# A change to a kernel

A Trainium2 kernel in raw Bass. Each change is traced through the code before it is run; then its result is given, and at the end why.

## The inputs

From the reference program:

~~~python
kernel_name = 'mk_gnn_ffn_d1_gnn_r32_c3d6ba'
~~~

The reference program's inputs, by name, type and shape:

~~~text
x: float32 [3125, 256]
src: int32 [53125]
dst: int32 [53125]
edge_attr_64: float32 [53125, 64]
node_vec1: float32 [3125, 1]
L0_gnn_W_self: float32 [256, 256]
L0_gnn_W_func: float32 [256, 256]
L0_gnn_W_att: float32 [1, 576]
L0_ffn_router_w: float32 [8, 256]
L0_ffn_w1: float32 [8, 682, 256]
L0_ffn_w2: float32 [8, 256, 682]
L0_ffn_w3: float32 [8, 682, 256]
~~~

## The kernel

This version passes the check below. Parts that the changes do not touch are left out, as marked.

~~~python
from contextlib import ExitStack
import concourse.bass as bass
from concourse import mybir
P = 128
N, C, EDGES, EF = 3125, 256, 53125, 64
E, H = 8, 682
TILES = -(-N // P)
NP = TILES * P
G = 512
KG = G // P
LOADS = 8
GROUPS = -(-EDGES // (LOADS * G)) * LOADS
# ... lines 13 to 19 left out
PAIR = 2 * G
# ... lines 21 to 23 left out
W_RING = 5
# ... lines 25 to 32 left out
BLOCKS = [(a, min(G, NP - a)) for a in range(0, NP, G)]
ZR = C + 2
TR = C + E
X_SLOTS = TILES * C // (KG * ZR)
KC = C // P
# ... lines 38 to 44 left out
W1_AT, W3_AT, W2_AT = 0, KC * H, 2 * KC * H
WE = W2_AT + NH * C
# ... lines 47 to 55 left out
QE = GROUPS * G // P
# ... lines 57 to 61 left out
LATE = max(S2 * SLOTS + H + 2 * HPAD + NH * P + 2 * C, KC * NP)
# ... lines 63 to 67 left out
def build(nc, x, src, src_batch, dst, dst_by_edge, dst_ends, mark_rows, wt, w_func, w_func_t, w_self_t, att_nodes, att_edge,
# ... lines 69 to 74 left out
    with ExitStack() as ctx:
        def sb(name, shape, dt=fp32):
            return ctx.enter_context(nc.sbuf_tensor(name, shape, dt))
        def sem(name):
            return ctx.enter_context(nc.semaphore(name))
        with nc.sbuf_tensor("early", [P, 5, WE], fp32) as early:
            pass
        split_w = sb("split_w", [P, 4 * WE], fp32r)
        operands = sb("operands", [P, WE], fp32r)
        W = sb("W", [P, RAW, WE])
        acc = sb("acc", [P, (TILES + 1) * ZR])
        late = sb("late", [P, LATE])
        ident = sb("ident", [P, P])
        iota_row = sb("iota_row", [P, P])
        before = sb("before", [P, P])
        ones = sb("ones", [P, 2 * P])
        zero_rows = sb("zero_rows", [P, C])
        wself_sb = sb("wself_sb", [P, KC, C])
        router_sb = sb("router_sb", [P, KC, E])
        wfunc_sb = sb("wfunc_sb", [P, KC, C])
        mirror = sb("mirror", [P, P])
        edge_sb = sb("edge_sb", [P, 2 * QE])
        att_n = sb("att_n", [P, KC, 2])
        node_id = sb("node_id", [P, TILES])
        valid = sb("valid", [P, TILES])
        thr = sb("thr", [P, TILES])
        scal = sb("scal", [P, TILES * 3])
        den_col = sb("den_col", [P, TILES])
        eps = sb("eps", [P, 1])
        inv_den = sb("inv_den", [P, TILES])
        has_edge = sb("has_edge", [P, TILES])
        no_edge = sb("no_edge", [P, TILES])
        logits = sb("logits", [P, TILES * E])
        first_of = sb("first_of", [1, 2, GROUPS], i32)
        flag = sb("flag", [1, 1], i32)
        split_next = sb("split_next", [1, SLOTS], i32)
        expert_of = sb("expert_of", [1, SLOTS], i32)
        slot_rows = sb("slot_rows", [P, SLOTS * 2], i32)
        xg = sb("xg", [P, RING, TR])
        tick = sb("tick", [P, 1])
        def carve(region, at, shape, dt=fp32):
            n = 1
            for d in shape:
                n *= d
            words = n if dt != bf16 else n // 2
            v = region[:, at:at + words]
            if dt != fp32:
                v = v.bitcast(dt)
            if len(shape) == 2:
                v = v.rearrange("p (a b) -> p a b", b=shape[1])
            return v, at + words
        edge_score = edge_sb[:, 0:QE]
        dst_rel = edge_sb[:, QE:2 * QE]
        ef = early[:, :, :].rearrange("p e w -> p (e w)")
        zg, o = carve(ef, 0, [AHEAD * KG, ZR])
        zg_flat = ef
        rows, o = carve(ef, o, [TILES, ZR])
        hot, o = carve(ef, o, [KG, WIN])
        hot_s2, o = carve(ef, o, [KG, WIN])
        src_here, o = carve(ef, o, [AHEAD // BATCH, BC], i32)
        score0, o = carve(ef, o, [2, KG])
        from_dst, o = carve(ef, o, [2, KG])
        score1, o = carve(ef, o, [2, KG])
        e_ring, o = carve(ef, o, [AHEAD * KG + 2])
        back_sb, o = carve(ef, o, [2 * BC])
        seg_max, o = carve(ef, o, [BC])
        below, o = carve(ef, o, [BC])
        prob, o = carve(ef, o, [AHEAD * KG])
        prob_neg, o = carve(ef, o, [AHEAD * KG])
        dist, o = carve(ef, o, [2, KG * P])
        q, o = carve(ef, o, [LOADS * KG])
        q_step, o = carve(ef, o, [RING, KG])
        bias, o = carve(ef, o, [2, 3])
        corr, o = carve(ef, o, [RING])
        small, o = carve(ef, o, [RING, 4])
        src_in, o = carve(ef, o, [LOADS, KG], i32)
        assert o <= 5 * WE
        x_all, o = carve(ef, 0, [TILES, C])
        dst_int, o = carve(ef, o, [3, QE], i32)
        broken, o = carve(ef, o, [QE])
        first_at, o = carve(ef, o, [GROUPS], i32)
        row_int, o = carve(ef, o, [4, G], i32)
        row_marks, o = carve(ef, o, [2, G])
        bad, o = carve(ef, o, [5])
        order_bad, o = carve(ef, o, [TILES + GROUPS // 2])
        first_f, o = carve(ef, o, [GROUPS])
        first_i, o = carve(ef, o, [GROUPS], i32)
        st6a, o = carve(ef, o, [TILES, 6])
        mv2a, o = carve(ef, o, [TILES, 2])
        std, o = carve(ef, o, [TILES])
        rstd, o = carve(ef, o, [TILES])
        att_v, o = carve(ef, o, [KC, 2])
        io_i, o = carve(ef, o, [P], i32)
        io_t, o = carve(ef, o, [TILES], i32)
        io_n, o = carve(ef, o, [TILES], i32)
        assert o <= AHEAD * KG * ZR
        st6, o = carve(ef, AHEAD * KG * ZR, [NODE_RING, 6])
        mv2, o = carve(ef, o, [NODE_RING, 2])
        norm2, o = carve(ef, o, [NODE_RING, 3])
        x_in, o = carve(ef, o, [NODE_RING, C])
        hn_in, o = carve(ef, o, [NODE_RING, C])
        x_hn, o = carve(ef, o, [NODE_RING, C])
        idle, o = carve(ef, o, [NODE_RING, C])
        x2, o = carve(ef, o, [NODE_RING, C])
        hn, o = carve(ef, o, [NODE_RING, C])
        hnT_in, o = carve(ef, o, [NODE_RING, C])
        share, o = carve(ef, o, [C])
        aggT, o = carve(ef, o, [C])
        hn2T, o = carve(ef, o, [C])
        assert o <= AHEAD * KG * ZR + TILES * ZR
        s2_row, o = carve(W[:, 2, :], 0, [NP])
        marks_ab, o = carve(W[:, 2, :], o, [2, 4 * P])
        assert o <= WE
        wf_nat, o = carve(W[:, 2, :], 0, [KC, C])
        Wf = W[:, :, :].rearrange("p e w -> p (e w)")
        vec_in, o = carve(Wf, 0, [W_RING, W_GROUPS // 2 * G])
        prob_hot, o = carve(Wf, max(o, WE), [3, KG * P])
        here_first, o = carve(Wf, o, [GROUPS])
        here_next, o = carve(Wf, o, [GROUPS])
        dst_at, o = carve(Wf, o, [QE])
        run_max, o = carve(Wf, o, [4 * P])
        marks_c, o = carve(Wf, o, [4 * P])
        assert o <= 2 * WE
        run_marks = [marks_ab[:, 0, :], marks_ab[:, 1, :], marks_c]
        xg_words = xg[:, :, :].rearrange("p a b -> p (a b)")
        att_pad, o = carve(xg_words, 0, [2 * GROUPS])
        score_rows, o = carve(xg_words, o, [G])
        assert o <= RING * TR
        hnT, o = carve(late, 0, [KC, NP])
        assert o <= LATE
        mask, o = carve(Wf, 0, [2, G])
        score, o = carve(Wf, o, [2, G])
        e_hi, o = carve(Wf, o, [2, G])
        e_lo, o = carve(Wf, o, [2, G])
        prob_n, o = carve(Wf, o, [2, G])
        probT, o = carve(Wf, o, [2, G])
        dst_in, o = carve(Wf, o, [LOADS * G], i32)
        assert o <= RAW * WE
        ohr, o = carve(acc, 0, [S2, P], bf16)
        oht, o = carve(acc, o, [S2, SLOTS], bf16)
        iota_b, o = carve(acc, o, [P], bf16)
        slots_f, o = carve(acc, o, [S2])
        slots_i, o = carve(acc, o, [S2], i32)
        st_i, o = carve(acc, o, [S2], i32)
        sr_i, o = carve(acc, o, [S2], i32)
        st_f, o = carve(acc, o, [S2])
        sr_f, o = carve(acc, o, [S2])
        st_b, o = carve(acc, o, [S2], bf16)
        sr_b, o = carve(acc, o, [S2], bf16)
        tile_b, o = carve(acc, o, [S2], bf16)
        io_slot, o = carve(acc, o, [SLOTS], i32)
        slot_no, o = carve(acc, o, [SLOTS])
        slot_b, o = carve(acc, o, [SLOTS], bf16)
        tok, o = carve(acc, o, [SLOTS])
        unused, o = carve(acc, o, [SLOTS])
        row_f, o = carve(acc, o, [SLOTS])
        exp_cmp, o = carve(acc, o, [SLOTS, E - 1])
        exp_f, o = carve(acc, o, [SLOTS])
        split_f, o = carve(acc, o, [SLOTS])
        behind_f, o = carve(acc, o, [SLOTS])
        p_plus1, o = carve(acc, o, [1])
        dump_p, o = carve(acc, o, [1])
        io_p, o = carve(acc, o, [1], i32)
        exp_neg, o = carve(acc, o, [E])
        io_e, o = carve(acc, o, [E], i32)
        assert o <= TILES * ZR
        moving, behind = carve(late, 0, [S2, 2 * SLOTS], bf16)
        o = behind
        s_act, o = carve(late, o, [H])
        hid, o = carve(late, o, [2, HPAD])
        y_out, o = carve(late, o, [2, C])
        y_part, o = carve(late, o, [C])
        assert o <= LATE
        o = behind
        ex, o = carve(late, o, [TILES, E])
        probs, o = carve(late, o, [TILES, E])
        rest, o = carve(late, o, [TILES, E])
        eq, o = carve(late, o, [TILES, E])
        cand, o = carve(late, o, [TILES, E])
        top0, o = carve(late, o, [TILES, E])
        top1, o = carve(late, o, [TILES, E])
        both, o = carve(late, o, [TILES, E])
        gates, o = carve(late, o, [TILES, E])
        cum, o = carve(late, o, [E, TILES])
        cum_ex, o = carve(late, o, [E, TILES])
        slot, o = carve(late, o, [E, TILES])
        tmp_ej, o = carve(late, o, [E, TILES])
# ... lines 262 to 267 stand in the diff
        hidT_hi = operands[:, 4 * C:4 * C + NH * P]
        hidT_lo = operands[:, 4 * C + NH * P:4 * C + 2 * NH * P]
        split_pairs = split_w[:, :].rearrange("p (b w) -> p b w", w=WE)
        scal_by_tile = scal[:, :].rearrange("p (t c) -> p t c", c=3)
        xg_flat = xg[:, :, :].rearrange("p a b -> p (a b)")
        ps = [ctx.enter_context(nc.psum_tensor(f"bank{b}", [P, 512], fp32)) for b in range(8)]
        pool_consts = sem("pool_consts")
        blank = sem("blank")
        late_ramps = sem("late_ramps")
        eps_ready = sem("eps_ready")
        vec_loaded = [sem(f"vec_loaded{k}") for k in range(W_RING)]
        vec_used = sem("vec_used")
        att_padded = sem("att_padded")
        w_copied = sem("w_copied")
        w_back = sem("w_back")
        edge_score_ready = sem("edge_score_ready")
        att_in = sem("att_in")
        weights_in = sem("weights_in")
        dst_in_now = sem("dst_in_now")
        x_first = [sem(f"x_first{k}") for k in range(len(X_LOADS))]
        x_loaded = [sem(f"x_loaded{k}") for k in range(NODE_RING)]
        z_stored = sem("z_stored")
        att_psum = sem("att_psum")
        att_ready = sem("att_ready")
        ones_set = sem("ones_set")
        bn_done = sem("bn_done")
        stats_ready = sem("stats_ready")
        std_ready = sem("std_ready")
        rstd_ready = sem("rstd_ready")
        hn_ready = sem("hn_ready")
        hnT_psum = sem("hnT_psum")
# ... lines 299 to 304 stand in the diff
        s2_spread = sem("s2_spread")
        chain = sem("chain")
        row_marks_ready = sem("row_marks_ready")
        marks_stored = sem("marks_stored")
        bad_ready = sem("bad_ready")
        bad_psum = sem("bad_psum")
        way_ready = sem("way_ready")
        early_free = sem("early_free")
        batch_src_in = [sem(f"batch_src_in{k}") for k in range(AHEAD // BATCH)]
        stream_over = sem("stream_over")
        den_clear = sem("den_clear")
        den_ready = sem("den_ready")
        idle_ready = sem("idle_ready")
        share_ready = sem("share_ready")
        aggT_psum = sem("aggT_psum")
        aggT_ready = sem("aggT_ready")
        xhn_ready = sem("xhn_ready")
        hs_psum = sem("hs_psum")
        or_idle = sem("or_idle")
        x2_ready = sem("x2_ready")
        bn2_done = sem("bn2_done")
        stats2_ready = sem("stats2_ready")
        std2_ready = sem("std2_ready")
        rstd2_ready = sem("rstd2_ready")
        norm2_ready = sem("norm2_ready")
        hn2_ready = sem("hn2_ready")
        hn2T_psum = sem("hn2T_psum")
        hn2T_ready = sem("hn2T_ready")
        logit_psum = sem("logit_psum")
        logit_ready = sem("logit_ready")
        both_stored = [sem(f"both_stored{k}") for k in range(NODE_RING)]
        dump_stored = sem("dump_stored")
        shifted = sem("shifted")
# ... lines 338 to 458 left out
        def split_hi(eng, e):
            for piece in range(2):
                nc.scalar.activation(split(e, 0, piece), raw(e, piece), ACT.Copy).then_inc(hi_split, 1)
# ... lines 462 to 497 left out
        def uses(k):
            return (TILES - k + NODE_RING - 1) // NODE_RING
        def window(eng, t):
            return eng.value_load(first_of[0:1, 0, bass.ds(t, 1)], min_val=0, max_val=NP - WIN)
        def tile_at(eng, t):
            return eng.value_load(first_of[0:1, 1, bass.ds(t, 1)], min_val=0, max_val=(TILES - 1) * ZR)
        @block.sync
        def _(sp):
            sp.dma_start(x_all[:, 0:1, :], x[0:P, :].rearrange("(t p) c -> p t c", p=P)).then_inc(x_first[0], 16)
            sp.dma_start(wf_nat, w_func.rearrange("(k p) c -> p k c", p=P)).then_inc(att_in, 16)
            sp.dma_start(att_n[:, :, :], att_nodes.rearrange("(k p) c -> p k c", p=P))\
                .then_inc(att_in, 16)
            for n, (t, m) in enumerate(X_LOADS):
                if n:
                    sp.dma_start(x_all[:, t:t + m, :], x[t * P:(t + m) * P, :].rearrange("(t p) c -> p t c", p=P))\
                        .then_inc(x_first[n], 16)
                if n == 2:
                    sp.dma_start(dst_int, dst_by_edge).then_inc(dst_in_now, 16)
                    sp.dma_start(first_of[:, :, :], dst_ends).then_inc(dst_in_now, 16)
                    sp.dma_start(first_i, dst_ends[:, 0, :].to_broadcast([P, GROUPS])).then_inc(dst_in_now, 16)
            sp.wait_ge(att_padded, 1)
            sp.dma_start(att_pad[0:EF, GROUPS - 2:GROUPS - 1], att_edge).then_inc(att_pad_in, 16)
            sp.dma_start(att_pad[EF:2 * EF, GROUPS - 1:GROUPS], att_edge).then_inc(att_pad_in, 16)
            def src_of(k, b):
                sp.dma_start(src_here[:, k, :], src_batch[bass.ds(b, 1), :, :].rearrange("b p k -> p (b k)"))\
                    .then_inc(batch_src_in[k], 16)
            for k in range(AHEAD // BATCH):
                src_of(k, k)
            def vectors_load(n):
                if n >= W_RING:
                    sp.wait_ge(vec_used, n - W_RING + 1)
                sp.dma_start(vec_in[:, n % W_RING, :], wt[n, :, :]).then_inc(vec_loaded[n % W_RING], 16)
            for n, (a, m) in enumerate(BLOCKS):
# ... lines 531 to 538 stand in the diff
            sp.dma_start(wself_sb[:, :, :], w_self_t.rearrange("(k p) c -> p k c", p=P))\
                .then_inc(weights_in, 16)
            sp.dma_start(router_sb[:, :, :], router.rearrange("(k p) c -> p k c", p=P))\
                .then_inc(weights_in, 16)
            sp.wait_ge(pool_consts, 8)
            sp.wait_ge(row_marks_ready, 2)
            for i in range(2):
                sp.dma_start(marks_tab[i, 1:QE + 1, :].rearrange("(g c) e -> g (c e)", c=KG), row_marks[0:GROUPS, i, :])\
                    .then_inc(marks_stored, 16)
                for edge in (0, QE + 1):
                    sp.dma_start(marks_tab[i, edge:edge + 1, :], zero_rows[0:1, 0:P]).then_inc(marks_stored, 16)
            sp.wait_ge(marks_stored, 16 * 6)
            sp.dma_start(out[DUMP:OUT_ROWS, :], zero_rows[:, :]).then_inc(dump_stored, 16)
            def later_vectors(until):
                for n in range(W_RING, until):
                    vectors_load(n)
            def expert_load(e):
                sp.dma_start(W[:, e, :], experts[e, :, :]).then_inc(experts_in[e % RAW], 16)
            def node_load(j, k, r):
                if at_least(j, NODE_RING):
                    sp.wait_ge(xhn_ready, j - NODE_RING + 1)
                    sp.wait_ge(idle_ready, j - NODE_RING + 1)
                    sp.wait_ge(hs_psum, j - NODE_RING + 1)
                sp.dma_start(x_in[:, k, :], x[cols(j, P), :]).then_inc(x_loaded[k], 16)
                sp.dma_start(hn_in[:, k, :], ztab[cols(j, P), 0:C]).then_inc(x_loaded[k], 16)
                sp.dma_start(hnT_in[:, k, :].rearrange("p (c n) -> p c n", n=P), hnT[:, :, cols(j, P)]).then_inc(x_loaded[k], 16)
            def in_order():
                def src_load(t, k, r):
                    if k % BATCH:
                        return
                    if at_least(t, AHEAD):
                        for i in range(BATCH):
                            sp.wait_ge(z_gathered[k + i], 16 * KG * r)
                        src_of(k // BATCH, batch(k, r))
                    if isinstance(t, int) and t == AHEAD - BATCH:
                        later_vectors(2 * W_RING)
# ... lines 575 to 578 left out
                def vectors_later(t, k, r):
                    if isinstance(t, int) and t in VECTORS_AT:
                        vectors_load(VECTORS_AT[t])
# ... lines 582 to 596 left out
            def general():
                later_vectors(W_LOADS)
                sp.wait_ge(edge_score_ready, len(PARTS))
                def load(n, k, r):
# ... lines 601 to 607 left out
                    sp.dma_start(dst_in[:, k * G:(k + 1) * G], dst[bass.ds(g, 1), :].to_broadcast([P, G]))\
# ... lines 609 to 638 left out
        def _(pool):
            nc.gpsimd.memset(att_pad, 0.0).then_inc(att_padded, 1)
            nc.gpsimd.memset(mirror[:, :], 0.0).then_inc(blank, 1)
            nc.gpsimd.memset(ident[:, :], 0.0).then_inc(blank, 1)
# ... lines 643 to 645 left out
            nc.gpsimd.affine_select(out=ident[:, :], in_=ident[:, :], compare_op=ALU.not_equal, fill=1.0,
# ... lines 647 to 656 left out
            pool.wait_ge(z_stored, 16 * len(BLOCKS))
# ... lines 658 to 698 left out
            for k in range(NODE_RING):
                pool.wait_ge(both_stored[k], 32 * uses(k))
            pool.wait_ge(slots_ready, 1)
            def add(t, k, r):
                pool.wait_ge(y_ready, t + 1)
                if at_least(t, 1):
                    pool.wait_ge(y_added, 16 * t)
                nc.gpsimd.indirect_dma_start(
                    out=out, out_offset=bass.IndirectOffsetOnAxis(ap=slot_rows[:, 2 * t + 1:2 * t + 2], axis=0),
                    in_=y_out[:, k % 2, :], in_offset=None, compute_op=ALU.add).then_inc(y_added, 16)
            def gather_rows(t, k, r):
                if at_least(t, RING):
                    pool.wait_ge(y_ready, t - RING + 1)
                nc.gpsimd.indirect_dma_start(
                    out=xg[:, k, :], out_offset=None, in_=ttab,
                    in_offset=bass.IndirectOffsetOnAxis(ap=slot_rows[:, 2 * t:2 * t + 1], axis=0))\
                    .then_inc(row_gathered[k], 16)
            def lo_piece(t, k, r):
                at_new_expert(pool, t, lambda e: split_lo(pool, nc.gpsimd, e, 1))
            def second_expert(t, k, r):
                if isinstance(t, int) and t == RING - 1:
                    for piece in range(2):
                        split_lo(pool, nc.gpsimd, 1, piece)
            run(pool, SLOTS, RING, SLOTS // RING, [(0, gather_rows), (4, add), (0, second_expert), (5, lo_piece)])
        @block.scalar
        def _(act):
            act.wait_ge(eps_ready, 1)
            def root(t):
                act.wait_ge(stats_ready, t + 1)
                nc.scalar.activation(std[:, t:t + 1], mv2a[:, t, 1:2], ACT.Sqrt, bias=eps[:, 0:1]).then_inc(std_ready, 1)
            def hnT_copy(t):
                act.wait_ge(hnT_psum, t + 1)
# ... lines 731 to 740 stand in the diff
                a, m = BLOCKS[n]
                act.wait_ge(s2_psum, n + 1)
                nc.scalar.activation(s2_row[:, a:a + m], ps[2 + n % 2][:, 0:m], ACT.Copy).then_inc(s2_spread, 1)
            act.wait_ge(ones_set, 1)
            for t in range(TILES + 2):
                if t < TILES:
# ... lines 747 to 756 stand in the diff
                n = PARTS[part][1] - PARTS[part][0]
                act.wait_ge(vec_used, PART_LOADS[part][1])
                if part:
                    act.wait_ge(w_back, part)
                nc.scalar.activation(score_rows[0:n, :], ps[1][0:n, 0:G], ACT.Copy).then_inc(w_copied, 1)
            scores_copy(0)
            act.wait_ge(pool_consts, 8)
            nc.scalar.activation(acc[:, :], zero_rows[:, 0:1].to_broadcast([P, (TILES + 1) * ZR]), ACT.Copy)\
                .then_inc(ones_set, 1)
            def share_of(j, k, r):
                act.wait_ge(den_ready, j + 1)
                if at_least(j, 1):
                    act.wait_ge(aggT_psum, j)
                nc.scalar.activation(share, acc[:, cols(j, ZR, C)], ACT.Copy,
                                     scale=inv_den[:, cols(j, 1)]).then_inc(share_ready, 1)
            def aggT_copy(j, k, r):
                act.wait_ge(aggT_psum, j + 1)
                if at_least(j, 1):
                    act.wait_ge(hs_psum, j)
                nc.scalar.activation(aggT, ps[4][:, C:2 * C], ACT.Copy).then_inc(aggT_ready, 1)
            def idle_of(j, k, r):
                act.wait_ge(den_ready, j + 1)
                act.wait_ge(x_loaded[k], 48 * (r + 1))
                if at_least(j, NODE_RING):
                    act.wait_ge(x2_ready, j - NODE_RING + 1)
                nc.scalar.activation(idle[:, k, :], hn_in[:, k, :], ACT.Copy,
                                     scale=no_edge[:, cols(j, 1)]).then_inc(idle_ready, 1)
            def std2(j, k, r):
                act.wait_ge(stats2_ready, j + 1)
                nc.scalar.activation(norm2[:, k, 0:1], mv2[:, k, 1:2], ACT.Sqrt, bias=eps[:, 0:1])\
                    .then_inc(std2_ready, 1)
            def hn_second(j, k, r):
# ... lines 789 to 794 left out
            def hn2T_copy(j, k, r):
# ... lines 796 to 798 left out
                nc.scalar.activation(hn2T, ps[7][:, 0:C], ACT.Copy).then_inc(hn2T_ready, 1)
# ... lines 800 to 805 left out
            def in_order():
# ... lines 807 to 810 left out
                def back_copy(t, k, r):
# ... lines 812 to 816 left out
                    nc.scalar.activation(back_sb, ps[4][:, 0:2 * BC], ACT.Copy).then_inc(back_ready, 1)
                def exps(t, k, r):
# ... lines 819 to 823 left out
                    nc.scalar.activation(prob_neg[:, k * KG:k * KG + BC], prob[:, k * KG:k * KG + BC], ACT.Copy,
# ... lines 825 to 830 left out
                def spread(t, k, r):
# ... lines 832 to 835 left out
                    for c in range(BY_ACT):
                        at = k * KG + c
                        last = nc.scalar.activation(prob_hot[:, k % 3, c * P:(c + 1) * P], dist[:, k % 2, c * P:(c + 1) * P],
                                                    ACT.Relu, bias=prob[:, at:at + 1], scale=prob_neg[:, at:at + 1])
# ... lines 840 to 845 left out
            def general():
                for part in range(1, len(PARTS)):
                    scores_copy(part)
                def q_copy(s, k, r):
# ... lines 850 to 852 left out
                    nc.scalar.activation(q_step[:, k, :], q[:, cols(s % LOADS, KG)], ACT.Copy).then_inc(q_ready, 1)
# ... lines 854 to 865 left out
                def probT_copy(s, k, r):
# ... lines 867 to 869 left out
                    nc.scalar.activation(probT[:, k % 2, :], ps[2 + k % 2][:, 0:G], ACT.Copy)\
# ... lines 871 to 887 left out
            def xT_copy(t, k, r):
# ... lines 889 to 891 left out
                nc.scalar.activation(xT_hi[:, (k % 2) * C:(k % 2 + 1) * C], ps[4][:, 0:C], ACT.Copy)\
                    .then_inc(xT_ready, 1)
            def silu_first(t, k, r):
                if at_least(t, 1):
                    act.wait_ge(hid_a_ready, t)
                act.wait_ge(up_a_psum, t + 1)
                nc.scalar.activation(s_act[:, 0:HA], ps[0][:, 0:HA], ACT.Silu).then_inc(silu_a, 1)
            def hidT_copy(t, k, r):
                act.wait_ge(hidT_psum, t + 1)
                if at_least(t, 1):
                    act.wait_ge(y_psum, t)
                nc.scalar.activation(hidT_hi[:, 0:4 * P], ps[6][:, 0:4 * P], ACT.Copy).then_inc(hidT_hi_ready, 1)
                nc.scalar.activation(hidT_hi[:, 4 * P:6 * P], ps[7][:, 0:2 * P], ACT.Copy).then_inc(hidT_hi_ready, 1)
            def silu_second(t, k, r):
                if at_least(t, 1):
                    act.wait_ge(hid_b_ready, 2 * t)
                act.wait_ge(up_b_psum, t + 1)
                nc.scalar.activation(s_act[:, HA:H], ps[2][:, 0:HB], ACT.Silu).then_inc(silu_b, 1)
            run(act, SLOTS, RING, 1, [(3, hi_parts), (1, silu_first), (2, hidT_copy), (0, xT_copy), (1, silu_second)])
        @block.tensor
        def _(pe):
            mm, tr = nc.tensor.matmul, nc.tensor.transpose
            pe.wait_ge(pool_consts, 4)
            pe.wait_ge(att_in, 16 * 2)
            for m in range(KC):
                for k in range(KC):
                    last = mm(ps[7][:, 2 * m:2 * m + 2], wf_nat[:, k, m * P:(m + 1) * P], att_n[:, k, :],
                              start=(k == 0), stop=(k == KC - 1))
            last.then_inc(att_psum, 1)
            def transposed(bank, rows_ap, chunks=KC):
                for c in range(chunks):
                    last = tr(bank[:, c * P:(c + 1) * P], rows_ap[:, c * P:(c + 1) * P], ident[:, :])
                return last
            def hn_T(t):
                pe.wait_ge(hn_ready, t + 1)
# ... lines 927 to 960 stand in the diff
                s2_block(n)
            pe.wait_ge(att_pad_in, 16 * 2)
            def scores_of(n):
                part = [b > n for a, b in PART_LOADS].index(True)
                first, end = PARTS[part]
                if n == PART_LOADS[part][0] and part:
                    pe.wait_ge(edge_score_ready, part)
                pe.wait_ge(vec_loaded[n % W_RING], 16 * (n // W_RING + 1))
                for m in range(W_GROUPS // 2):
                    g = n * W_GROUPS + 2 * m - first
                    last = mm(ps[1][0:end - first, 0:G], att_pad[:, GROUPS - 2 - g:GROUPS - 2 - g + end - first],
                              vec_in[:, n % W_RING, m * G:(m + 1) * G], start=(g == 0), stop=(g == end - first - 2))
                last.then_inc(vec_used, 1)
            def scores_back(part):
                n = PARTS[part][1] - PARTS[part][0]
                pe.wait_ge(w_copied, part + 1)
                for c in range(KG):
                    last = tr(ps[1][:, c * n:(c + 1) * n], score_rows[0:n, c * P:(c + 1) * P], ident[0:n, 0:n])
                last.then_inc(w_back, 1)
            for n in range(*PART_LOADS[0]):
                scores_of(n)
            scores_back(0)
            pe.wait_ge(s2_spread, len(BLOCKS))
            pe.wait_ge(weights_in, 16 * 3)
            def share_T(j, k, r):
                pe.wait_ge(share_ready, j + 1)
                if at_least(j, 1):
                    pe.wait_ge(aggT_ready, j)
                for c in range(KC):
                    last = tr(ps[4][:, C + c * P:C + (c + 1) * P], share[:, c * P:(c + 1) * P], ident[:, :])
                last.then_inc(aggT_psum, 1)
            def node_parts(j, k, r):
# ... lines 993 to 995 left out
                for c in range(KC):
                    mm(ps[6][:, 0:C], hnT_in[:, k, c * P:(c + 1) * P], wself_sb[:, c, :], start=(c == 0), stop=False)
                pe.wait_ge(aggT_ready, j + 1)
                for c in range(KC):
                    last = mm(ps[6][:, 0:C], aggT[:, c * P:(c + 1) * P], wfunc_sb[:, c, :],
                              start=False, stop=(c == KC - 1))
# ... lines 1002 to 1007 left out
            def logits_of(j, k, r):
                pe.wait_ge(hn2T_ready, j + 1)
                for c in range(KC):
                    last = mm(ps[7][:, C:C + E], hn2T[:, c * P:(c + 1) * P], router_sb[:, c, :],
                              start=(c == 0), stop=(c == KC - 1))
                last.then_inc(logit_psum, 1)
            def in_order():
# ... lines 1015 to 1020 left out
                def score_rows_of(t, k, r):
                    if k % BATCH:
                        return
                    at = k * KG
# ... lines 1025 to 1027 left out
                    for i, (lo, order) in enumerate(((0, ident), (1, ident), (2, mirror), (1, mirror))):
                        last = mm(ps[0][0:BC, i * P:(i + 1) * P], e_ring[:, at + lo:at + lo + BC], order[:, :],
                                  start=True, stop=True)
                    last.then_inc(rows_psum, 1)
                def runs_T(t, k, r):
# ... lines 1033 to 1039 left out
                    for i in range(2):
                        last = mm(ps[4][:, i * BC:(i + 1) * BC], run_max[0:BC, (2 * i + 1) * P:(2 * i + 2) * P],
                                  ident[0:BC, 0:BC], start=True, stop=True)
                    last.then_inc(runs_back, 1)
                def mirror_back(t, k, r):
# ... lines 1045 to 1047 left out
                    mm(ps[5][:, 0:BC], mirror[:, :], back_sb[:, BC:2 * BC], start=True, stop=True).then_inc(mirrored, 1)
# ... lines 1049 to 1052 left out
                def weighted(t, k, r):
# ... lines 1054 to 1059 left out
                    for c in range(KG):
                        last = mm(ps[2 + k // 2 % 2][:, 0:ZR], prob_hot[:, k % 3, c * P:(c + 1) * P], zg[:, k * KG + c, :],
# ... lines 1062 to 1067 left out
            def general():
# ... lines 1069 to 1073 left out
                def scores(s, k, r):
# ... lines 1075 to 1077 left out
                    for c in range(KG):
                        last = mm(ps[k % 2][:, c * P:(c + 1) * P], q_step[:, k, c:c + 1].to_broadcast([P, P]),
                                  ident[:, :], start=True, stop=True)
# ... lines 1081 to 1087 left out
                def weighted(s, k, r):
                    b = k % 2
                    at = once(pe, (s % LOADS) * (KG * ZR))
# ... lines 1091 to 1093 left out
                    for c in range(KG):
                        last = mm(ps[4 + b][:, 0:ZR], probT[:, b, c * P:(c + 1) * P], zg_flat[:, bass.ds(at + c * ZR, ZR)],
# ... lines 1096 to 1103 left out
            mm(ps[0][:, 0:RE], before[:, :], chosen, start=True, stop=True)
            mm(ps[1][:, 0:RE], ones[:, 0:P], chosen, start=True, stop=True).then_inc(rank_psum, 1)
            pe.wait_ge(onehot_ready, 1)
            for q in range(S2):
                last = mm(ps[2][:, 0:2 * SLOTS], ohr[:, q, :], moving[:, q, :], start=(q == 0),
# ... lines 1109 to 1118 left out
            def up(e, k, lo, n, banks):
                at = once(pe, (e % 2) * (2 * WE) + lo)
                for bank, w in zip(banks, (W1_AT, W3_AT)):
                    passes = [(x, part * WE, c) for x, part in ((xT_hi, 0), (xT_hi, 1), (xT_lo, 0))
                              for c in range(KC)]
                    for i, (x, part, c) in enumerate(passes):
                        last = mm(bank[:, 0:n], x[:, (k % 2 * KC + c) * P:(k % 2 * KC + c + 1) * P],
                                  split_w[:, bass.ds(at + (part + w + c * H), n)], start=(i == 0),
# ... lines 1127 to 1143 left out
            def hidden_T(t, k, r):
# ... lines 1145 to 1148 left out
                for i, (a, n) in enumerate(HC):
                    last = tr(ps[6 + i // 4][:, (i % 4) * P:(i % 4 + 1) * P], hid[:, k % 2, a:a + P], ident[:, :])
                last.then_inc(hidT_psum, 1)
            def down(t, k, r):
                two = once(pe, (expert(t) % 2) * 2)
# ... lines 1154 to 1156 left out
                def high(i):
                    return mm(ps[5][:, 0:2 * C].rearrange("p (b c) -> p b c", c=C), hidT_hi[:, i * P:(i + 1) * P],
                              split_pairs[:, bass.ds(two, 2), W2_AT + i * C:W2_AT + (i + 1) * C],
# ... lines 1160 to 1163 left out
                for i in range(NH - 1):
                    mm(ps[5][:, 0:C], hidT_lo[:, i * P:(i + 1) * P],
                       split_pairs[:, bass.ds(two, 1), W2_AT + i * C:W2_AT + (i + 1) * C], start=False, stop=False)
# ... lines 1167 to 1169 left out
        def _(dve):
# ... lines 1171 to 1191 left out
            for t in range(TILES + 2):
# ... lines 1193 to 1200 left out
                if t == 2:
                    dve.wait_ge(att_psum, 1)
                    for m in range(KC):
                        last = v.tensor_copy(att_v[:, m, :], ps[7][:, 2 * m:2 * m + 2])
# ... lines 1205 to 1213 left out
            v.tensor_tensor(dst_rel.rearrange("p (g c) -> p g c", c=KG), dst_rel.rearrange("p (g c) -> p g c", c=KG),
                            first_f.unsqueeze(2).to_broadcast([P, GROUPS, KG]), ALU.subtract)
# ... lines 1216 to 1219 left out
            starts = first_f.rearrange("p (u two) -> p u two", two=2)
# ... lines 1221 to 1250 left out
            dve.wait_ge(s2_spread, len(BLOCKS))
# ... lines 1252 to 1258 left out
            def den_of(j, k, r):
                den = acc[:, bass.ds(j * ZR + (C + 1), 1)]
# ... lines 1261 to 1298 left out
            def in_order():
                near = iota_row[:, 0:WIN].unsqueeze(1).to_broadcast([P, KG, WIN])
# ... lines 1301 to 1305 left out
                def runs(t, k, r):
# ... lines 1307 to 1314 left out
                    v.tensor_tensor_scan(run_max[0:BC, :], run_marks[k // BATCH][0:BC, :], ps[0][0:BC, 0:G], MASKED,
                                         ALU.add, ALU.max).then_inc(runs_ready, 1)
                def plus_s1(t, k, r):
# ... lines 1318 to 1321 left out
                    v.tensor_tensor(hot, near, dst_rel[:, cols(t, KG)].unsqueeze(2).to_broadcast([P, KG, WIN]),
                                    ALU.is_equal).then_inc(hot_ready, 1)
                def s2_at(t, k, r):
                    dve.wait_ge(hot_ready, t + 1)
                    v.tensor_tensor(hot_s2, hot, s2_row[:, bass.ds(at_window.pop(), WIN)].unsqueeze(1)
                                    .to_broadcast([P, KG, WIN]), ALU.mult).then_inc(hot_s2_ready, 1)
# ... lines 1328 to 1353 left out
                def spread_rest(t, k, r):
# ... lines 1355 to 1357 left out
                    for c in range(BY_ACT, KG):
                        at = k * KG + c
                        last = v.tensor_scalar(prob_hot[:, k % 3, c * P:(c + 1) * P], iota_row[:, :],
                                               dst_at[:, cols(t * KG + c, 1)], prob[:, at:at + 1], ALU.is_equal, ALU.mult)
# ... lines 1362 to 1368 left out
                def add_sums(t, k, r):
# ... lines 1370 to 1372 left out
                    at = tile_at(dve, t - 1)
# ... lines 1374 to 1379 left out
                    for to, of, done in ((at, here_first, sums_added), (at + ZR, here_next, next_added)):
                        v.scalar_tensor_tensor(acc[:, bass.ds(to, ZR)], ps[2 + k // 2 % 2][:, 0:ZR], of[:, cols(t - 1, 1)],
                                               acc[:, bass.ds(to, ZR)], ALU.mult, ALU.add).then_inc(done, 1)
# ... lines 1383 to 1398 left out
            def general():
# ... lines 1400 to 1402 left out
                v.memset(scal_by_tile[:, :, 2], NO_MAX).then_inc(scal_set, 1)
                v.tensor_scalar(scal_by_tile[:, :, 1], scal_by_tile[:, :, 0], SLOPE, None, ALU.mult).then_inc(scal_set, 1)
                dve.wait_ge(scal_set, 2)
                def mask_of(s, k, r):
                    dve.wait_ge(dst_here_now, s + 1)
                    v.tensor_scalar(mask[:, k % 2, :], dst_in[:, cols(s % LOADS, G)], node(s),
                                    MASKED, ALU.not_equal, ALU.mult).then_inc(masked, 1)
                def largest(s, k, r):
# ... lines 1411 to 1414 left out
                    v.tensor_tensor_reduce(out=score[:, b, :], in0=ps[b][:, 0:G], in1=mask[:, b, :], scale=1.0,
# ... lines 1416 to 1443 left out
                def add_sum(s, k, r):
# ... lines 1445 to 1447 left out
                    at = acc[:, cols(tile(s), ZR)]
                    v.scalar_tensor_tensor(at, at, corr[:, k:k + 1], ps[4 + k % 2][:, 0:ZR], ALU.mult, ALU.add)\
# ... lines 1450 to 1459 left out
            def over_e(a):
                return a.unsqueeze(2).to_broadcast([P, TILES, E])
# ... lines 1462 to 1472 left out
            en = exp_neg.unsqueeze(1).to_broadcast([P, TILES, E])
# ... lines 1474 to 1498 left out
            link(v.tensor_tensor(tmp_ej, e8[:, 0, :].unsqueeze(2).to_broadcast([P, E, TILES]),
                                 t25[:, 0, :].unsqueeze(1).to_broadcast([P, E, TILES]), ALU.is_gt))
# ... lines 1501 to 1507 left out
            link(v.tensor_tensor(slot, slot, e8[:, 4, :].unsqueeze(2).to_broadcast([P, E, TILES]), ALU.add))
# ... lines 1509 to 1529 left out
            v.tensor_tensor(ohr, iota_b.unsqueeze(1).to_broadcast([P, S2, P]),
                            sr_b.unsqueeze(2).to_broadcast([P, S2, P]), ALU.is_equal)
            link(v.tensor_tensor(oht, slot_b.unsqueeze(1).to_broadcast([P, S2, SLOTS]),
                                 st_b.unsqueeze(2).to_broadcast([P, S2, SLOTS]), ALU.is_equal))
            v.tensor_tensor(moving[:, :, 0:SLOTS], oht, tile_b.unsqueeze(2).to_broadcast([P, S2, SLOTS]),
# ... lines 1535 to 1537 left out
            link(v.tensor_tensor(exp_cmp, e8[:, 3, 1:E].unsqueeze(1).to_broadcast([P, SLOTS, E - 1]),
                                 slot_no.unsqueeze(2).to_broadcast([P, SLOTS, E - 1]), ALU.is_le))
# ... lines 1540 to 1572 left out
            def xT_low(t, k, r):
                dve.wait_ge(xT_ready, t + 1)
                at = slice((k % 2) * C, (k % 2 + 1) * C)
                v.tensor_tensor(xT_lo[:, at], ps[4][:, 0:C], xT_hi[:, at].bitcast(fp32), ALU.subtract)\
                    .then_inc(xT_lo_ready, 1)
            def hidT_low(t, k, r):
                if at_least(t, 1):
                    dve.wait_ge(y_psum, t)
                for bank, lo, hi, copied in ((ps[6], 0, 4, 1), (ps[7], 4, 5, 2)):
                    dve.wait_ge(hidT_hi_ready, 2 * t + copied)
                    at = slice(lo * P, hi * P)
                    v.tensor_tensor(hidT_lo[:, at], bank[:, lo % 4 * P:lo % 4 * P + (hi - lo) * P],
                                    hidT_hi[:, at].bitcast(fp32), ALU.subtract)
# ... lines 1586 to 1603 left out
def kernel(x, src, dst, edge_attr_64, node_vec1, L0_gnn_W_self, L0_gnn_W_func, L0_gnn_W_att,
# ... lines 1605 to 1614 left out
    n = GROUPS * G
    up = [w.transpose(0, 2, 1).reshape(E, KC, P, H).transpose(0, 2, 1, 3).reshape(E, P, KC * H) for w in (w1, w3)]
# ... lines 1617 to 1620 left out
    dst_rows = pad(dst, n + G, PAD_DST).reshape(GROUPS + 1, G)
# ... lines 1622 to 1626 left out
    mark_rows = np.stack([a.reshape(GROUPS, G) for a in (near, prev, turned[0], turned[1])], axis=1)
    by_edge = np.stack([a.reshape(QE, P).T for a in shifts], axis=1)
    ends = np.stack([near.reshape(GROUPS, G)[:, 0], near.reshape(GROUPS, G)[:, -1]])[None]
    arrays = {
# ... lines 1631 to 1637 left out
        "in_wt": f(pad(ea, n).reshape(W_LOADS, W_GROUPS // 2, 2, G, EF).transpose(0, 2, 4, 1, 3)
                   .reshape(W_LOADS, P, W_GROUPS // 2 * G)),
# ... lines 1640 to 1654 left out
~~~

## The check

Each version is built for the chip and then run in the instruction-level simulator with its race detector on. The run must end, and the outputs must be finite and agree with the reference within bounds. A version can fail by a data race, a semaphore race, a deadlock, NaN or inf, wrong values, a read of memory that it has not written, or a refusal by the build. The simulator fills memory that was never written with NaN and refuses most reads of bytes that still belong to an earlier tile.

## Change 1, to the kernel above

~~~diff
--- before.py
+++ after.py
@@ -262,6 +262,7 @@
         t25, o = carve(late, o, [6, TILES])
         e8, o = carve(late, o, [6, E])
         assert o <= LATE
+        s_row, o = carve(acc, 0, [2, G])
         acc_by_tile = acc[:, :].rearrange("p (t c) -> p t c", c=ZR)
         xT_hi = operands[:, 0:2 * C]
         xT_lo = operands[:, 2 * C:4 * C]
@@ -299,6 +300,8 @@
         hnT_ready = sem("hnT_ready")
         s1_psum = sem("s1_psum")
         z_ready = sem("z_ready")
+        s_row_psum = sem("s_row_psum")
+        s_row_ready = sem("s_row_ready")
         row_int_in = sem("row_int_in")
         att_pad_in = sem("att_pad_in")
         s2_psum = sem("s2_psum")
@@ -531,8 +534,8 @@
                 sp.wait_ge(z_ready, 2 * (n + 1))
                 sp.dma_start(ztab[a:a + m, :].rearrange("(t p) c -> p t c", p=P), rows[:, a // P:(a + m) // P, :])\
                     .then_inc(z_stored, 16)
-                if n < W_RING - 1:
-                    vectors_load(n)
+            for n in range(W_RING - 1):
+                vectors_load(n)
             sp.dma_start(row_int[0:GROUPS, :, :], mark_rows).then_inc(row_int_in, 16)
             vectors_load(W_RING - 1)
             sp.dma_start(wfunc_sb[:, :, :], w_func_t.rearrange("(k p) c -> p k c", p=P)).then_inc(weights_in, 16)
@@ -731,10 +734,16 @@
                 nc.scalar.activation(hnT[:, :, t * P:(t + 1) * P],
                                      ps[t % 4][:, 0:C].rearrange("p (c n) -> p c n", n=P), ACT.Copy)\
                     .then_inc(hnT_ready, 1)
+            def s_row_copy(n):
+                m = BLOCKS[n][1]
+                act.wait_ge(s_row_psum, n + 1)
+                if n >= 2:
+                    act.wait_ge(s1_psum, n - 1)
+                nc.scalar.activation(s_row[0:2, n % 2, 0:m], ps[5 + n % 2][0:2, 0:m], ACT.Copy).then_inc(s_row_ready, 1)
             def s_copy(n):
                 a, m = BLOCKS[n]
                 act.wait_ge(s1_psum, n + 1)
-                two = ps[5 + n % 2][:, 0:m // P * 2].rearrange("p (t two) -> p two t", two=2)
+                two = ps[(4, 7)[n % 2]][:, 0:m // P * 2].rearrange("p (t two) -> p two t", two=2)
                 nc.scalar.activation(scal_by_tile[:, a // P:(a + m) // P, 0], two[:, 1, :], ACT.Copy).then_inc(z_ready, 1)
                 nc.scalar.activation(rows[:, a // P:(a + m) // P, C], two[:, 0, :], ACT.Copy).then_inc(z_ready, 1)
             def s2_copy(n):
@@ -747,10 +756,13 @@
                     root(t)
                 if 0 <= t - 2 < TILES:
                     hnT_copy(t - 2)
-                if t % 4 == 0 and t >= 8:
-                    s_copy((t - 8) // 4)
-            for n in range(TILES // 4 - 1, len(BLOCKS)):
-                s_copy(n)
+                if t % KG == 2 and t >= KG + 2:
+                    s_row_copy(t // KG - 1)
+                if t % KG == 3 and t >= KG + 3:
+                    s_copy(t // KG - 1)
+            s_copy(len(BLOCKS) - 2)
+            s_row_copy(len(BLOCKS) - 1)
+            s_copy(len(BLOCKS) - 1)
             for n in range(len(BLOCKS)):
                 s2_copy(n)
             def scores_copy(part):
@@ -927,34 +939,43 @@
                 if t >= 4:
                     pe.wait_ge(hnT_ready, t - 3)
                 transposed(ps[t % 4], rows[:, t, 0:C]).then_inc(hnT_psum, 1)
-            def s_of(t):
-                n = t * P // G
-                pe.wait_ge(hnT_ready, t + 1)
-                if t * P % G == 0 and n >= 2:
+            def s_rows(n):
+                a, m = BLOCKS[n]
+                pe.wait_ge(hnT_ready, (a + m) // P)
+                if n >= 2:
+                    pe.wait_ge(s_row_ready, n - 1)
+                for c in range(KC):
+                    last = mm(ps[5 + n % 2][0:2, 0:m], att_v[:, c, :], hnT[:, c, a:a + m], start=(c == 0), stop=(c == KC - 1))
+                last.then_inc(s_row_psum, 1)
+            def s_cols(n):
+                pe.wait_ge(s_row_ready, n + 1)
+                if n >= 2:
                     pe.wait_ge(z_ready, 2 * (n - 1))
-                at = 2 * (t - n * KG)
-                for c in range(KC):
-                    last = mm(ps[5 + n % 2][:, at:at + 2], hnT[:, c, t * P:(t + 1) * P], att_v[:, c, :],
-                              start=(c == 0), stop=(c == KC - 1))
-                if t % KG == KG - 1 or t == TILES - 1:
-                    last.then_inc(s1_psum, 1)
+                for i in range(BLOCKS[n][1] // P):
+                    last = mm(ps[(4, 7)[n % 2]][:, 2 * i:2 * i + 2], s_row[0:2, n % 2, i * P:(i + 1) * P], ident[0:2, 0:2],
+                              start=True, stop=True)
+                last.then_inc(s1_psum, 1)
             for t in range(TILES + 3):
                 if t < TILES:
                     hn_T(t)
                 if t == 2:
                     pe.wait_ge(att_ready, 1)
-                if t >= 3:
-                    s_of(t - 3)
+                if t % KG == 1 and t >= KG + 1:
+                    s_rows(t // KG - 1)
+                if t % KG == 2 and t >= KG + 2:
+                    s_cols(t // KG - 1)
+            s_rows(len(BLOCKS) - 1)
+            s_cols(len(BLOCKS) - 1)
+            pe.wait_ge(z_ready, 2 * (len(BLOCKS) - 1))
             pe.wait_ge(bad_ready, 1)
             mm(ps[7][0:1, 0:1], bad[:, 4:5], ones[:, 0:1], start=True, stop=True).then_inc(bad_psum, 1)
             def s2_block(n):
                 a, m = BLOCKS[n]
-                pe.wait_ge(z_ready, 2 * (n + 1))
                 if n >= 2:
                     pe.wait_ge(s2_spread, n - 1)
-                for i in range(m // P):
-                    last = mm(ps[2 + n % 2][:, i * P:(i + 1) * P], scal_by_tile[:, a // P + i, 0:1].to_broadcast([P, P]),
-                              ident[:, :], start=True, stop=True)
+                for c in range(KC):
+                    last = mm(ps[2 + n % 2][:, 0:m], att_v[:, c, 1:2].to_broadcast([P, P]), hnT[:, c, a:a + m],
+                              start=(c == 0), stop=(c == KC - 1))
                 last.then_inc(s2_psum, 1)
             pe.wait_ge(hnT_ready, TILES)
             for n in range(len(BLOCKS)):
~~~

### Trace

1. Hunks in order.
 - Line 262: `s_row` is carved from `acc` at word 0, shape [2, 512] fp32, 1024 words per partition.
 - Line 299: new semaphores `s_row_psum` and `s_row_ready`.
 - SP: `vectors_load(0..3)` moves from between the `ztab` stores to after all seven.
 - ACT: `s_row_copy` reads ps[5]/ps[6] rows 0:2 into `s_row`. `s_copy` now reads ps[4]/ps[7]. The loop schedule changes.
 - PE: `s_of` becomes `s_rows` (ps[5]/ps[6]) and `s_cols` (ps[4]/ps[7]). A wait on `z_ready` comes before the `bad` matmul on ps[7].
 - PE: `s2_block` reads `att_v` and `hnT` instead of `scal_by_tile` and `ident`, and loses its `z_ready` wait.

2. Sizes. TILES = 25, NP = 3200, and BLOCKS has seven entries: six of 512 and (3072, 128). KG = 4, KC = 2, ZR = 258. `acc` holds 26 * 258 = 6708 words, so 1024 fit and no memory is added.

3. Operand legality and meaning. `s_rows` has stationary `att_v[:, c, :]` (K 128, M 2) and moving `hnT[:, c, a:a + m]` (at most 512). The output `[0:2, 0:m]` is at most 2 KiB, one bank. The Trainium skill's PSUM page limits one matmul output to one bank of 512 fp32, which holds. Row j gets the sum over channels of att_v[.,j] * hnT. `s_cols` has stationary `s_row[0:2, ...]` (K 2, M 128) and moving `ident[0:2, 0:2]`, so output column 2i+j on partition p is row j of node iP+p. That is what `s_of` wrote. `s_copy` views 2*(m/P) columns as `p two t`, unchanged in meaning.

4. Can the accumulation groups disturb each other? Each `s_rows` group opens and closes with two consecutive matmuls in its own bank. Each `s_cols` matmul is a complete group on disjoint columns. A later start clears bits, not data, and nothing returns to the earlier columns to accumulate. Closed.

5. First trips. PE at t=5 issues `hn_T(5)`, then `s_rows(0)` waiting `hnT_ready` 4. ACT reaches `hnT_copy(3)` at t=5, after `root(5)`. It does not need `s_row_psum` before t=6. ACT t=6: `root(6)`, `hnT_copy(4)`, `s_row_copy(0)` waiting `s_row_psum` 1, given at PE t=5. PE t=6: `hn_T(6)`, fed by `root(6)` which precedes the copy, then `s_cols(0)` waiting `s_row_ready` 1. ACT t=7: `s_copy(0)` waits `s1_psum` 1. No cycle.

6. Middle trip, n=3. PE t=17 waits `hnT_ready` 16 (tile 15, ACT t=17) and `s_row_ready` 2, so the ps[6] data of block 1 has been copied. ACT t=18 waits `s_row_psum` 4 and `s1_psum` 2, so `s_cols(1)` has finished with slot 1. PE t=18 waits `s_row_ready` 4 and `z_ready` 4: both copies of blocks 0 and 1 are done, so ps[7] is free.

7. Last trips. PE t=25 gives `s_rows(5)` (`hnT_ready` 24, from ACT t=25) and t=26 gives `s_cols(5)`. ACT t=26 does `hnT_copy(24)` before `s_row_copy(5)`. Next ACT runs `s_copy(5)`, `s_row_copy(6)`, `s_copy(6)`. PE runs `s_rows(6)` (`hnT_ready` 25, `s_row_ready` 5) and `s_cols(6)` (`s_row_ready` 7, `z_ready` 10). In-loop `s_copy` covers 0..4 at t=7..23, so every block is visited once, in order, and `z_ready` ends at 14.

8. Does ps[7] collide with the attention vectors or with `bad`? The first attention matmuls write ps[7], and DVE copies them to `att_v`. PE waits `att_ready` 1 at t=2, before `s_cols(1)` at t=10. Its increment is in unprinted lines, but `att_v` already had to be ready there. The last `s_cols` in ps[7] is block 5, and `pe.wait_ge(z_ready, 12)` covers both its copies before `mm(ps[7][0:1, 0:1], ...)`. Block 6 lives in ps[4].

9. Are ps[4], ps[5] and ps[6] free later? The last read of ps[5] by `s_row_copy(6)` gives `s_row_ready` 7, met by `s_cols(6)`. ACT's read of ps[4] precedes all its `s2_spread` increments, and PE waits `s2_spread` 7 before the node and edge phases. The removed `z_ready` 14 wait is replaced by that.

10. `s_row` shares words with `acc`. ACT's zeroing of `acc` comes after `s_copy(6)`, which waited `s1_psum` 7, so PE's last read is complete. ACT's own last write is ordered through `s_row_ready` 7 and `s1_psum` 7. The late carves over words 0..1023 begin with `ohr`, written in the slot phase. Closed.

11. SP move. `vec_loaded` counts and slots are unchanged. The stores need only `z_ready`, and no block copy depends on a vector, so there is no cycle. `mark_rows` still loads before vector 4.

12. `s2_block` values. The stationary operand is column 1 of `att_v` broadcast to 128 columns, moving is `hnT`, so every output row is s2 for that block, as before. `scal` column 0 was also column 1. Banks 2 and 3: `hnT_ready` 25 means ACT has read all the transposes, and `s2_spread` n-1 guards reuse. `hnT` is complete by the same wait.

13. `att_v` lifetime: is it overwritten before `s2_block(6)` reads it? Offsets: x_all 6400, dst_int to 7648, broken to 8064, first_at to 8168, row_int to 10216, row_marks to 11240, then up to `rstd` at 11780. `att_v` is words 11780 to 11783, inside the `zg` region, row 45, so the gather for group 11 writes it. Formerly PE's last read of it was `s_of`, covered by `z_stored`. Now the reads run past `z_ready` 14. Printed Pool waits `z_stored` 112, and that alone does not cover `s2_block`. `early_free` exists for this region and is declared after `way_ready`. DVE waits `s2_spread` 7 just before its stream functions, which would cover the reads if `early_free` follows it. The lines holding its increment and wait are left out, so no unordered pair is shown, but this remains the risk.

14. Weighing. Handshakes, banks, slots, counts and values of the new path all close. The riskiest new access is `att_v[:, c, 1:2]` in `s2_block` against the gathers. The printed line that would close it is `dve.wait_ge(s2_spread, len(BLOCKS))`, through `early_free`. If that fails, a data race appears first. The forecast is a pass, with that reservation.

Verdict before the run: it passes the check (chance of passing: 66 in 100).

### Result

The version failed with a data race.

~~~text
RaceCondition: Single-core race (core 0)
WRITE(early) without proper synchronization with prior op READ(early) which is PE instruction #107, but this WRITE is only synchronized with PE instructions through #94. The current op is SDMA packets on SWDGE queue 0 (qPoolDynamic) engines 0,1,2,3,4,5,6,7,8,9,10,11,12,13,14,15 (#45 on engine 0).
Prior Instruction I-9412 :  PE Matmult wait:S[s2_spread]>=5 out=[dt.float32@bank2_set:[[512, 128], [1, 128]]] in=[dt.float32@late_set+3072:[[6400, 128], [1, 128]], dt.float32@early_set+11781:[[21320, 128], [0, 128]]] start_tensor_calc=True stop_tensor_calc=False tile_size=(128, 128) tile_position=(0, 0) 
Current Instruction I-1262 :  PL DMACopy out=[dt.float32@early_set+11610:[[21320, 128], [1, 258]]] in=[dt.float32@ztab_set:[[258, 3200], [1, 258]], dt.int32@early_set+19199:[[21320, 128], [1, 1]], R[Pool_last_index_1260]] queue=qPoolDynamic mode=Copy oob_is_err=True cce_op=AluOpType.bypass single_packet=False ant_dge_precooked=False  update:S[z_gathered11]+=16
~~~

## Trying a fix

Step 13 found it. `I-9412`, PE #107, is the first matmul of `s2_block(6)` (`s2_spread` >= 5), reading `att_v` column 1 at word 11781. The `z_gathered11` gather writes 11610 to 11867, ordered only through PE #94, the `bad` matmul. Repair: keep `att_v` outside `early`, in the equally shaped, already consumed `att_n`.

~~~diff
--- before.py
+++ after.py
@@ -164,5 +164,5 @@
         std, o = carve(ef, o, [TILES])
         rstd, o = carve(ef, o, [TILES])
-        att_v, o = carve(ef, o, [KC, 2])
+        att_v = att_n[:, :, :]
         io_i, o = carve(ef, o, [P], i32)
         io_t, o = carve(ef, o, [TILES], i32)
~~~

`att_n` lies outside the gathered region. DVE overwrites it only after `att_psum` 1, raised by the last matmul that reads it, and PE waits for `att_ready` before reading the result. No semaphore count or allocation grows; the three carves after it move down four words, still in gathered rows 45 and 46. Left over are an unprinted use of `att_n` and a later fault in the new bank handshakes; both look unlikely. Chance of passing: 88 in 100.

The patched version passed the check.

The pass confirms that moving `att_v` out of `early` removes the conflict and that the values still agree; the patched version was not run on a chip. It cures the fault: no wait is added, and the gather of the message is still not made to wait for `s2_block`. It gives up the original contents of `att_n` after the copy. A Pool wait for `s2_psum` 7 beside the `z_stored` wait was another place to mend; it was not run.

## Why change 1 failed

A buffer whose last reader is a compute instruction may be overwritten by another engine or a DMA only once that reader is known to be done. Before the change that reader was `s_of`, which the `ztab` stores, and so Pool's `z_stored` wait, came after; `s2_block` read `scal_by_tile`, outside `early`. The rule comes from the message, and the Trainium skill's big-picture page calls unsynchronised access to the same memory a real hazard. A chip could load gathered data as weights (not run).

The trace in hindsight. Step 13 reached the place and left it. Its offsets recount correctly, and it stated that `z_stored` "alone does not cover `s2_block`". It then leaned on `early_free` and on `dve.wait_ge(s2_spread, len(BLOCKS))` and treated the missing order as a reservation. No printed line ties a Pool gather to either: `early_free` was known only from its declaration, and the DVE wait orders DVE's own later work.

The printed chain showed the change of order. The old last reader fed `s1_psum`, then `z_ready`, then `z_stored`, which Pool waits for. The new reader feeds `s2_psum` and `s2_spread`, and the Pool wait printed ahead of the stream names neither.

Step 14 called the access the riskiest and still offered the DVE line as what "would close it", so the forecast of a pass rested on an ordering that no step established. The patched version passed with the rest of the change in place, so the run showed no second fault behind this one.

To carry over. When a change adds a later read of a buffer carved from a reused region, follow the waits of the engine or DMA that next writes those bytes back to that new last read. A semaphore chain that covered the old last reader need not cover the new one.
